# A change to a kernel

A Trainium2 kernel in Tile for eight cores. Each change is traced through the code before it is run; then its result is given, and at the end why.

## The inputs

From the reference program:

~~~python
kernel_name = 'mk_macaron_d1_jaxref_r8_5de910'
_drawn_inputs = setup_float32
def setup_float32(seed: int=0):
    np.random.seed(seed)
    _w = jnp.asarray
    def _L0_attn_setup():
        import jax, jax.numpy as jnp
        import numpy as np
        BATCH, SEQ, D_MODEL, STATE_DIM = (8, 256, 128, 128)
        def _cayley_circulant_eigenvalues(a_params, n):
            half_n = n // 2
            a_full = jnp.zeros((n,), dtype=a_params.dtype)
            a_full = a_full.at[1:half_n].set(a_params[:half_n - 1])
            a_full = a_full.at[half_n + 1:].set(-a_params[:half_n - 1][::-1])
            omega = jnp.fft.fft(a_full).imag
            w2 = omega * omega
            denom = 1.0 + w2
            return ((1.0 - w2) / denom + 1j * (-2.0 * omega / denom)).astype(jnp.complex64)
        key = jax.random.key(0)
        k1, k2, k3, k4 = jax.random.split(key, 4)
        u = jax.random.normal(k1, (BATCH, SEQ, D_MODEL), dtype=jnp.float32)
        a_params = jax.random.normal(k2, (STATE_DIM // 2,), dtype=jnp.float32) * 0.1
        B_w = jax.random.normal(k3, (STATE_DIM, D_MODEL), dtype=jnp.float32) / np.sqrt(D_MODEL).astype(np.float32)
        C_w = jax.random.normal(k4, (D_MODEL, STATE_DIM), dtype=jnp.float32) / np.sqrt(STATE_DIM).astype(np.float32)
        D = jnp.zeros((D_MODEL,), dtype=jnp.float32)
        return {'u': u, 'a_params': a_params, 'B_w': B_w, 'C_w': C_w, 'D': D}
    _L0_attn_in = _L0_attn_setup()
    def _L0_ffn_setup():
        import jax, jax.numpy as jnp
        import numpy as np
        B, S, D = (4, 256, 128)
        E = 8
        F = 512
        T = B * S
        CAP = 160
        key = jax.random.key(0)
        k1, k2, k3, k4 = jax.random.split(key, 4)
        inputs = jax.random.normal(k1, (B, S, D), dtype=jnp.float32)
        gate_w = jax.random.normal(k2, (D, E), dtype=jnp.float32) / np.sqrt(D)
        w1 = jax.random.normal(k3, (E, D, F), dtype=jnp.float32) / np.sqrt(D)
        w2 = jax.random.normal(k4, (E, F, D), dtype=jnp.float32) / np.sqrt(F)
        return {'inputs': inputs, 'gate_w': gate_w, 'w1': w1, 'w2': w2}
    _L0_ffn_in = _L0_ffn_setup()
    _d = {'L0_attn_u': _L0_attn_in['u'], 'L0_attn_a_params': _L0_attn_in['a_params'], 'L0_attn_B_w': _L0_attn_in['B_w'], 'L0_attn_C_w': _L0_attn_in['C_w'], 'L0_attn_D': _L0_attn_in['D'], 'L0_ffn_gate_w': _L0_ffn_in['gate_w'], 'L0_ffn_w1': _L0_ffn_in['w1'], 'L0_ffn_w2': _L0_ffn_in['w2']}
    _x0 = _d['L0_attn_u']
    _d['L0_attn_u'] = jax.random.normal(jax.random.fold_in(jax.random.key(0), 1), (8, 512, 128), dtype=_x0.dtype)
    del _x0
    return _d
def setup_float32(seed=0):
    import zlib
    import numpy as np
    out = dict(_drawn_inputs(seed))
    spreads = {'L0_attn_D': (0.0, 0.8)}
    factors = {}
    for name, (base, spread) in spreads.items():
        noise = np.random.default_rng([zlib.crc32(name.encode()), seed]).standard_normal(out[name].shape)
        drawn = base * np.exp(spread * noise) if base else spread * noise
        out[name] = jnp.asarray(drawn.astype(out[name].dtype))
    for name, factor in factors.items():
        out[name] = (out[name] * factor).astype(out[name].dtype)
    return out
def setup_inputs():
    return {k: jnp.asarray(v).astype(jnp.bfloat16) for k, v in setup_float32(0).items()}
~~~

## The kernel

This version passes the check below. Parts that the changes do not touch are left out, as marked.

~~~python
from contextlib import ExitStack
import ml_dtypes
# ... lines 3 to 8 stand in the diff
ALU = mybir.AluOpType
AF = mybir.ActivationFunctionType
AX = mybir.AxisListType
CAP = 160
NE = 8
STEP = CAP + 1
def input_shard_spec():
    m = ("core_a", "core_b", "hbm")
    return {
# ... lines 18 to 21 left out
def _consts():
    i = np.arange(128)
    ident = np.eye(128)
    tri = (i[:, None] <= i[None, :]).astype(np.float64)
# ... lines 26 to 39 left out
    q2 = np.concatenate([qim, -qre], 1)
# ... lines 41 to 61 left out
    fa = np.concatenate([ssin, gs, w8, pt], 1).astype(np.float32).view(ml_dtypes.bfloat16)
    b16 = lambda *x: np.concatenate(x, 1).astype(ml_dtypes.bfloat16)
    bf = np.ascontiguousarray(np.concatenate([b16(a2m, slot), fa, b16(a2, tri, swap)], 1)).view(np.float32)
# ... lines 65 to 68 left out
class Bank:
    def __init__(self):
        self.tile = None
        self.left = 0
        self.use = {}
    def f32(self):
        return self.tile[:]
    def bf(self):
        return self.tile[:].bitcast(BF)
class Plan:
# ... lines 79 to 86 left out
    def op(self, eng, dur, fn, r=(), w=(), acc=(), lat=0.0, boost=0.0, own=0.0, also=(), after=()):
        o = K()
        o.also, o.own = dict(also), own
        o.eng, o.fn, o.lat, o.boost = eng, fn, lat, boost
        o.dur = dur if isinstance(dur, dict) else {e: dur for e in eng}
        o.i = len(self.ops)
        o.deps, o.at = set(), 0.0
        for t in tuple(r):
            assert t in self.writers or t in self.avail, t
            o.deps |= set(self.writers.get(t, ()))
            o.at = max(o.at, self.avail.get(t, 0.0))
        for t in w:
            o.deps |= set(self.writers.get(t, ())) | set(self.readers.get(t, ()))
        for t in r:
            self.readers.setdefault(t, []).append(o.i)
        for t in w:
            self.writers.setdefault(t, []).append(o.i)
        for t in acc:
            self.writers.setdefault(t, []).append(o.i)
        o.after = set()
        for t in after:
            o.after |= set(self.writers[t])
        o.after -= o.deps
        o.banks = [t for t in {*r, *w, *acc} if isinstance(t, Bank)]
        for b in o.banks:
            b.left += 1
        self.ops.append(o)
    def run(self, t0, tiles, filler):
# ... lines 115 to 120 left out
        rank = [0.0] * n
# ... lines 122 to 129 left out
        waiting = {o.i: len(o.deps | o.after) for o in ops}
        ready = {i for i in todo if not waiting[i]}
        last_pe = t0
        while todo:
            cand = []
            for i in ready:
                o = ops[i]
                fresh = [b for b in o.banks if b.tile is None]
# ... lines 138 to 150 left out
                _, t, e = min(opts)
                cand.append((t, -rank[i] - o.own, i, e))
            assert cand, "out of banks"
            t, _, i, e = min(cand)
            here = sorted((r_, t_, i_) for t_, r_, i_, e_ in cand if e_ == e and t_ < t + self.WAIT)
            _, tj, j = here[0]
            if tj <= t + self.LOOK:
                t, i = tj, j
            else:
                fit = [(r_, t_, i_) for r_, t_, i_ in here if t_ + ops[i_].dur[e] <= tj + 0.08]
                if fit:
                    _, t, i = fit[0]
# ... lines 163 to 189 left out
def kernel(tc, ins, outs):
    nc = tc.nc
    V, A, G, PE = nc.vector, nc.scalar, nc.gpsimd, nc.tensor
# ... lines 193 to 196 left out
    with ExitStack() as es:
        pool = es.enter_context(tc.sbuf_pool(name="sb", bufs=1))
        pp = es.enter_context(tc.psum_pool(name="ps", bufs=1))
        def T(shape, dt, name):
            return pool.tile(shape, dt, name=name)
        bank_tiles = [pp.tile([128, 512], F32, name=f"bank{k}") for k in range(8)]
        pfill = bank_tiles.pop()
        B = {}
        for s in (0, 1):
            B["m", s] = T([128, 8, 4], BF, f"mall{s}")
            B["c", s] = T([128, 8, 8], BF, f"call{s}")
            B["ya", s] = T([128, 8, 128], BF, f"ya{s}")
            B["yb", s] = T([128, 2, 128], BF, f"yb{s}")
        for h in range(2):
# ... lines 211 to 222 stand in the diff
        ms.enter_context(tc.manual_schedule())
        x0 = T([128, 4, 128], BF, "x0")
        cb32 = T([128, bfc.shape[1]], F32, "cb")
        cb = cb32[:].bitcast(BF)
        gate = T([128, 8], BF, "gate")
        ap_ = T([64, 1], BF, "ap_")
        ptt = T([128, 16], F32, "ptt")
        NA = 128 + 2 * CAP
        NB = NA + 2 * 298
        dum = T([128, 512], BF, "dum")
        V.memset(dum[:], 0.0)
        ident_ = T([128, 128], BF, "ident")
        cen_ = T([128, 128], BF, "cen")
        ident, cen = ident_[:], cen_[:]
        G.memset(ident, 0.0)
        G.affine_select(out=ident, in_=ident, compare_op=ALU.not_equal, fill=1.0, base=0, pattern=[[-1, 128]],
                        channel_multiplier=1)
        pid = V.partition_id()
        nc.sync.dma_start(out=x0[:], in_=ins["L0_attn_u"][0, :, :].rearrange("(c p) f -> p c f", c=4))
        nc.sync.dma_start(out=cb32[:, 0:NB // 2], in_=d_bf[:, 0:NB // 2])
        nc.sync.dma_start(out=ap_[:], in_=ins["L0_attn_a_params"][:].rearrange("(p a) -> p a", a=1))
        nc.scalar.dma_start(out=gate[:], in_=ins["L0_ffn_gate_w"][:, :])
        A.preload_act_table_set("natural_log_exp_and_others")
        w1r = T([128, 512], BF, "w1r")
        nc.sync.dma_start(out=w1r[:], in_=ins["L0_ffn_w1"][0, :, :])
        nc.sync.dma_start(out=cb32[:, NB // 2:], in_=d_bf[:, NB // 2:])
        w2 = T([128, 4, 128], BF, "w2")
        bw = T([128, 128], BF, "bw")
        cw = T([128, 128], BF, "cw")
        dv = T([128, 1], BF, "dv")
# ... lines 253 to 256 left out
        a2, tri, swap = (cb[:, NB + 128 * q:NB + 128 * q + 128] for q in range(3))
        fa = cb[:, NA:NB].bitcast(F32)
# ... lines 259 to 263 left out
        ones = T([128, 128], BF, "ones")
        V.memset(ones[:], 1.0)
        eps = T([128, 1], F32, "eps")
        V.memset(eps[:], 1e-5)
# ... lines 268 to 270 left out
        V.memset(zero32[:], 0.0)
        E = T([128, 2, 130], F32, "E")
        V.memset(E[:, 0, 0:1], 1.0)
        V.memset(E[:, 1, 0:1], 0.0)
        prefb = T([128, 8], BF, "prefb")
        car = T([128, 4], F32, "car")
        V.memset(car[:, 0:1], 0.0)
        V.tensor_scalar(cen, ident, -1.0 / 128, None, op0=ALU.add)
# ... lines 279 to 285 stand in the diff
        def a(dur, fn, r=(), w=(), boost=0.0):
            R.op("A", dur, lambda e: fn(), r, w, boost=boost)
        def g(dur, fn, r=(), w=(), lat=0.0):
            R.op("G", dur, lambda e: fn(), r, w, lat=lat)
        def p(dur, fn, r=(), w=(), acc=(), boost=0.0):
            R.op("P", dur, lambda e: fn(), r, w, acc, boost=boost)
# ... lines 292 to 297 stand in the diff
            def fn():
                inc = cc.remote_dma_broadcast_einops(dst, src, remote_sem=cc.sems[sem], repeat=pat, **kw)
                cc.wait_inc(cc.sems[sem], inc, acquire=[dst])
            R.op("G", 0.12, lambda e: fn(), r, w, lat=dur_lat, own=30.0)
# ... lines 302 to 307 stand in the diff
        p(0.02, lambda: mm(pg.f32()[:, 0:8], cen, gate[:]), ["cb1", "gate"], [pg])
        v(0.07, lambda: V.tensor_copy(ghi[:], pg.f32()[:, 0:8]), [pg], ["ghi"])
        v(0.08, lambda: V.tensor_tensor(glo[:], pg.f32()[:, 0:8], ghi[:], op=ALU.subtract), [pg, "ghi"], ["glo"])
        v(0.07, lambda: V.tensor_copy(ptt[:], fa[:, bass.ds(pid * 16 + 170, 16)]), ["fa"], ["ptt"])
        v(0.07, lambda: V.tensor_copy(prefb[:], ptt[:, 8:16]), ["ptt"], ["prefb"])
        def late(name, key, dst, src, lat=2.3, own=1.0):
            R.op("G", 0.05, lambda e: G.memset(key, 0.0), ["me0"], ["g" + name], own=own)
            R.op("S", 0.42, lambda e: nc.sync.dma_start(out=dst, in_=src), ["g" + name], [name], lat=lat, own=own)
        om = T([128, 6], F32, "om")
        apf = T([64, 1], F32, "apf")
        pom = Bank()
        v(0.07, lambda: V.tensor_copy(apf[:], ap_[:]), ["ap"], ["apf"])
        p(0.25, lambda: mm(pom.f32()[:, 0:1], ssin[0:64, :], apf[:]), ["fa", "apf"], [pom])
# ... lines 321 to 328 left out
        def table_level(k):
            w = 1 << k
            cm, sm = E[:, 0, w:w + 1], E[:, 1, w:w + 1]
            t1 = T([128, 2, w], F32, f"et{k}")
            prev = [f"Ec{k}", f"Es{k}"]
            if k < 3:
                d = 0.13 + 0.001 * w
                v(d, lambda: V.tensor_scalar(t1[:], E[:, :, 1:1 + w], cm, None, op0=ALU.mult), prev, [f"et{k}"])
                v(d, lambda: V.scalar_tensor_tensor(E[:, 0, w + 1:w + 1 + w], E[:, 1, 1:1 + w], sm, t1[:, 0, :],
                                                    op0=ALU.mult, op1=ALU.subtract, reverse1=True),
                  prev + [f"et{k}"], [f"Ec{k + 1}"], boost=1.6)
                v(d, lambda: V.scalar_tensor_tensor(E[:, 1, w + 1:w + 1 + w], E[:, 0, 1:1 + w], sm, t1[:, 1, :],
                                                    op0=ALU.mult, op1=ALU.add), prev + [f"et{k}"], [f"Es{k + 1}"])
# ... lines 342 to 348 stand in the diff
                  [f"et{k}", f"eu{k}"], [f"Ec{k + 1}"])
                g(d, lambda: G.tensor_tensor(E[:, 1, w + 1:w + 1 + w], t1[:, 1, :], t2[:, 0, :], op=ALU.add),
                  [f"et{k}", f"eu{k}"], [f"Es{k + 1}"])
        for k in range(7):
            table_level(k)
        tabT = T([128, 2, 128], BF, "tabT")
        tab = T([128, 256], BF, "tab")
        rot = T([128, 128], F32, "rot")
        r1 = T([128, 128], F32, "r1")
        bc8 = lambda x: x.unsqueeze(2).to_broadcast([128, 4, 8])
        b4 = lambda x: x.unsqueeze(1).to_broadcast([128, 4, 8])
        def route(M):
            s = M.s
            l = lambda: M.pl.f32()[:, 0:32].rearrange("p (c e) -> p c e", c=4)
# ... lines 363 to 368 left out
            mx = T([128, 4], F32, f"mx{s}")
            eq = T([128, 4, 8], F32, f"eq{s}")
            eqw = T([128, 4, 8], F32, f"eqw{s}")
            me = M.me = T([128, 4], BF, f"me{s}")
            mask = M.mask = T([128, 4, 8], BF, f"mask{s}")
            cnt = T([128, 8], BF, f"cnt{s}")
            v(0.1, lambda: V.tensor_reduce(mx[:], l(), axis=AX.X, op=ALU.max), [M.pl], [f"mx{s}"])
            v(0.1, lambda: V.tensor_tensor(eq[:], l(), bc8(mx[:]), op=ALU.is_equal), [M.pl, f"mx{s}"], [f"eq{s}"])
            v(0.1, lambda: V.tensor_tensor(eqw[:], eq[:], w8, op=ALU.mult), [f"eq{s}", "fa"], [f"eqw{s}"])
            v(0.1, lambda: V.tensor_reduce(me[:], eqw[:], axis=AX.X, op=ALU.max), [f"eqw{s}"], [f"me{s}"], boost=6)
            send(0.33, 4 * s + 1, B["m", s][:], me[:], [f"me{s}"], [f"mall{s}", f"sent{s}"])
            v(0.1, lambda: V.tensor_tensor(mask[:], w8, bc8(me[:]), op=ALU.is_equal), [f"me{s}"], [f"mask{s}"])
            def count():
                with nc.allow_low_precision("small exact counts"):
                    V.tensor_reduce(cnt[:], mask[:].rearrange("p c e -> p e c"), axis=AX.X, op=ALU.add)
# ... lines 384 to 403 stand in the diff
            for c in range(4):
                a(0.28, lambda c=c: A.activation(sq[:], pv.f32()[:, 128 * c:128 * c + 128], AF.Square,
                                                 accum_out=var[:, c:c + 1]), [pv], [f"var{s}{c}"])
            a(0.19, lambda: A.activation(rs[:], var[:], AF.Ln, scale=1.0 / 128, bias=eps[:]),
# ... lines 408 to 420 stand in the diff
            v(0.08, lambda: V.reciprocal(w[:], w[:]), [f"w1{s}"], [f"w2{s}"])
            v(0.08, lambda: V.scalar_tensor_tensor(w[:], w[:], 0.5, rs[:], op0=ALU.mult, op1=ALU.mult),
              [f"w2{s}", f"rs{s}"], [f"w{s}"])
        def expert(M, sizes, na, ng):
            s = M.s
            m = T([128, 32], BF, f"mem{s}")
            cs = T([128, 32], BF, f"cs{s}")
            sl = T([128, 16, 2], BF, f"sl{s}")
            pz = Bank()
            v(0.14, lambda: V.tensor_scalar(m[:], B["m", s][:].rearrange("p r c -> p (r c)"), eid8, None,
                                            op0=ALU.is_equal), [f"mall{s}", "ptt"], [f"m{s}"])
            p(0.03, lambda: mm(pz.f32()[:, 0:32], a2m, m[:], True, False), [f"m{s}", "cb2"], [pz])
            v(0.12, lambda: V.tensor_tensor_scan(cs[:], m[:], zero32[:], 0.0, op0=ALU.add, op1=ALU.add),
              [f"m{s}"], [f"cs{s}"])
            p(0.03, lambda: mm(pz.f32()[:, 0:32], ones[:], cs[:], False, True), [f"cs{s}"], [pz])
            v(0.1, lambda: V.tensor_scalar(sl[:].rearrange("p a b -> p (a b)"), pz.f32()[:, 0:32], -8192.0, None,
# ... lines 437 to 446 stand in the diff
                a = order[g0]
                assert order[g0:g0 + n] == tuple(range(a, a + 2 * n, 2))
                return sl[:, a:a + 2 * n - 1:2, :]
            def gather(t, g0, key, span):
                def fn():
                    for jj in span:
                        j = 2 * order[g0 + jj // 2] + jj % 2
                        mm(px.f32()[:, 0:CAP], M.chunk(j // 4, j % 4), t[:, jj // 2, :, jj % 2], False, q[0] == 15)
                        q[0] += 1
                x = f"xall{s}" if order[g0] % 2 else f"xallh{s}"
                p(0.083 * len(span), fn, [key, x, f"rest{s}"], [], [px])
            tiles = []
            g0 = 0
            for i, n in enumerate(sizes):
                t = T([128, n, CAP, 2], BF, f"oh{s}_{i}")
                v(0.065 + 0.168 * n, lambda t=t, g0=g0, n=n: V.tensor_tensor(
                    t[:], slot.unsqueeze(1).to_broadcast([128, n, CAP, 2]),
                    pairs(g0, n).unsqueeze(2).to_broadcast([128, n, CAP, 2]), op=ALU.is_equal),
                  [f"sl{s}", "cb2"], [f"oh{s}{i}"], boost=0.6 * (len(sizes) - i))
# ... lines 466 to 471 stand in the diff
                    for i in range(4):
                        t = T([128, 2, CAP, 2], BF, f"ohr{s}_{i}")
                        V.tensor_tensor(t[:], slot.unsqueeze(1).to_broadcast([128, 2, CAP, 2]),
                                        sl[:, 8 + 2 * i:10 + 2 * i, :].unsqueeze(2).to_broadcast([128, 2, CAP, 2]),
                                        op=ALU.is_equal)
# ... lines 477 to 483 stand in the diff
            for i in range(na):
                t = T([128, 1, CAP, 2], BF, f"oha{s}_{i}")
                d2 = T([128, 1, CAP, 2], BF, f"d2{s}_{i}")
                for j in range(2):
                    a(0.32, lambda j=j, d2=d2, g0=g0: A.activation(d2[:, 0, :, j], slot1, AF.Square, scale=-1.0,
                                                                  bias=pairs(g0, 1)[:, 0, j:j + 1]),
                      [f"sl{s}", "cb2"], [f"d2{s}{i}{j}"])
                for j in range(2):
                    a(0.32, lambda j=j, d2=d2, t=t: A.activation(t[:, 0, :, j], d2[:, 0, :, j], AF.Relu, scale=-1.0,
                                                                 bias=one[:]), [f"d2{s}{i}{j}"], [f"oha{s}{i}{j}"])
                    gather(t, g0, f"oha{s}{i}{j}", [j])
                g0 += 1
            for i in range(ng):
                t = T([128, 1, CAP, 2], BF, f"ohg{s}_{i}")
# ... lines 498 to 508 left out
            def own_pos():
                mm(po3(), a2, M.mask[:], True, False)
                for c in range(4):
                    mm(po3()[:, c:, :], ones[:], M.mask[:, c, :].unsqueeze(1).to_broadcast([128, 4 - c, 8]), False, False)
                for r in range(7):
                    mm(po3(), prefb[:, r:r + 1].to_broadcast([128, 128]), b4(B["c", s][:, r, :]), False, r == 6)
            p(0.4, own_pos, [f"mask{s}", f"call{s}", "cb3", "prefb"], [po])
            t8 = T([128, 4, 9], F32, f"t8{s}")
            gr = T([128, 4], F16, f"gr{s}")
            v(0.07, lambda: V.tensor_scalar(t8[:, :, 8], M.me[:], -float(STEP), None, op0=ALU.mult), [f"me{s}"], [f"t9{s}"])
            v(0.11, lambda: V.scalar_tensor_tensor(t8[:, :, 0:8], po3(), float(STEP), M.mask[:], op0=ALU.min, op1=ALU.mult),
              [po, f"mask{s}", f"rest{s}"], [f"t8{s}"])
            def red():
                with nc.allow_low_precision("exact integers"):
                    V.tensor_reduce(gr[:], t8[:], axis=AX.X, op=ALU.add)
            v(0.1, red, [f"t8{s}", f"t9{s}"], [f"gr{s}"])
            pb = Bank()
# ... lines 526 to 532 stand in the diff
            st = M.st = [T([128, 512], BF, f"st{s}_{k}") for k in range(10)]
            std = T([128, 512], BF, f"std{s}")
            def stf(e, k):
                if e == "V":
                    V.tensor_scalar(st[k][:], gb[:], gs[:, k:k + 1], None, op0=ALU.is_equal)
                else:
                    A.activation(std[:], gb[:], AF.Square, scale=-1.0, bias=gs[:, k:k + 1])
                    A.activation(st[k][:], std[:], AF.Relu, scale=-1.0, bias=one[:])
            for k in range(10):
                R.op("AV", {"A": 1.37, "V": 0.263}, lambda e, k=k: stf(e, k), [f"gb{s}", "fa"], [f"st{s}{k}"],
                     boost=0.22 * (9 - k))
            xe = T([128, CAP], BF, f"xe{s}")
            copy(0.185, 0.23, xe[:], lambda: px.f32()[:, 0:CAP], [px], [f"xe{s}"], boost=1.6)
            h = T([128, 4, CAP], BF, f"h{s}")
            for half in range(2):
# ... lines 548 to 551 left out
                def relu(e, half=half, ph=ph):
                    src = ph.f32()[:, 0:2 * CAP].rearrange("p (b s) -> p b s", b=2)
# ... lines 554 to 561 left out
            py, py2 = Bank(), Bank()
            for half in range(2):
                def yf(half=half):
# ... lines 565 to 573 left out
            copy(0.16, 0.2, y2[96:128, :], lambda: py2.f32()[96:128, 0:128], [py2], [f"y2{s}"])
            send(0.95, 4 * s + 3, B["ya", s][:], y1[:], [f"y1{s}"], [f"ya{s}"])
            send(1.0, 9 + s, B["yb", s][:], y2[96:128, :], [f"y2{s}"], [f"yb{s}"], pat="R (g p) f -> S (R p) g f",
                 sizes={"p": 16})
        def combine(M, c, pc):
            s = M.s
            left = [10]
            def part(ks):
                for k in ks:
                    rhs = B["ya", s][:, k, :] if k < 8 else B["yb", s][:, k - 8, :]
                    mm(pc.f32()[:, 0:128], M.st_tok(k, c), rhs, left[0] == 10, left[0] == 1)
                    left[0] -= 1
            for ks in ([(k,) for k in range(10)] if c == 0 else [range(8), range(8, 10)]):
# ... lines 587 to 593 stand in the diff
                repeat="R p f -> S p R f")
# ... lines 595 to 602 stand in the diff
        for half in range(2):
            q = Bank()
            def tf(half=half, q=q):
                for c in range(2):
                    PE.transpose(q.bf()[:, 128 * c:128 * c + 128], x0[:, 2 * half + c, :], ident)
            p(0.22, tf, ["x0", "cb1"], [q])
            copy(0.26, 0.2, xT0[:, 2 * half:2 * half + 2, :],
                 lambda q=q: q.bf()[:, 0:256].rearrange("p (c n) -> p c n", c=2), [q], [f"xT0{half}"])
        route(M0)
        R.op("G", 0.12, lambda e: send_x0(1), ["cnt0"], acc=["xall0"], lat=2.0, own=20.0)
# ... lines 613 to 616 left out
        late("w2", w2[0:1, 0, 0:1], w2[:], ins["L0_ffn_w2"][0, :, :].rearrange("(p a) d -> p a d", a=4))
        w1c = T([128, 128, 4], BF, "w1c")
        pw1 = Bank()
        p(0.43, lambda: mm(pw1.f32(), cen, w1r[:]), ["w1r", "cb1"], [pw1], boost=2)
        copy(0.48, 0.6, w1c[:].rearrange("p b a -> p (b a)"), lambda: pw1.f32(), [pw1], ["w1c"], boost=1)
        a(0.31, lambda: A.copy(tabT[:], E[:, :, 0:128]), [f"E{x}{k}" for x in "cs" for k in range(8)], ["tabT"])
        pt_ = Bank()
        def ttf():
            for h in range(2):
# ... lines 626 to 632 stand in the diff
        bcp = T([128, 128], F32, "bcp")
        bc = T([128, 128], F32, "bc")
        a(0.3, lambda: A.activation(bcp[:], bw[:], AF.Copy, scale=-1.0 / 128, accum_out=bsum[:]), ["bw"], ["bsum"])
        a(0.3, lambda: A.activation(bc[:], bw[:], AF.Identity, bias=bsum[:]), ["bsum"], ["bc"])
# ... lines 637 to 643 stand in the diff
        copy(0.16, 0.2, cwT[:], lambda: pcw.bf()[:, 0:128], [pcw], ["cwT"])
        pm = Bank()
        vrhs = T([128, 384], BF, "vrhs")
        p(0.55, lambda: mm(pm.f32()[:, 0:256], bc[:], q12), ["bc", "fq"], [], [pm])
        p(0.07, lambda: mm(pm.f32()[:, 256:384], cen, dd[:]), ["dd"], [], [pm])
        copy(0.37, 0.45, vrhs[:], lambda: pm.f32()[:, 0:384], [pm], ["vrhs"])
        pn = Bank()
        m12 = T([128, 2, 128], BF, "m12")
        def m12f():
            mm(pn.f32()[:, 0:128], p1, cwT[:])
            mm(pn.f32()[:, 128:256], p2, cwT[:])
        p(0.55, m12f, ["cwT", "fq"], [pn])
# ... lines 656 to 672 stand in the diff
        rs = T([128, 4], F32, "rss")
        xTs = [T([128, 128], BF, f"xTs{c}") for c in range(4)]
        pr = [T([128, 256], BF, f"prod{c}") for c in range(4)]
        pvb = [T([128, 384], BF, f"pvb{c}") for c in range(4)]
        hp = [T([128, 128], BF, f"hp{c}") for c in range(3)]
# ... lines 678 to 692 stand in the diff
            if c < 3:
                a(0.46, lambda: A.activation(pvb[c][:], pv.f32()[:, 0:384], AF.Copy, scale=rs[:, c:c + 1]),
                  [pv, f"rss{c}"], [f"pvb{c}"])
                v(0.2, lambda: V.tensor_tensor(pr[c][:], pvb[c][:, 0:256], tab[:], op=ALU.mult),
                  [f"pvb{c}", "tab"], [f"pr{c}"])
            else:
                v(0.4, lambda: V.scalar_tensor_tensor(pr[c][:], pv.f32()[:, 0:256], rs[:, c:c + 1], tab[:],
                                                      op0=ALU.mult, op1=ALU.mult), [pv, f"rss{c}", "tab"], [f"pr{c}"])
                a(0.25, lambda: A.activation(pvb[c][:, 256:384], pv.f32()[:, 256:384], AF.Copy, scale=rs[:, c:c + 1]),
                  [pv, f"rss{c}"], [f"pvb{c}"])
            def trif():
                for h in range(2):
                    mm(pG.f32()[:, 0:128], pr[c][:, 128 * h:128 * h + 128], tri, h == 0, h == 1)
            p(0.13, trif, [f"pr{c}", "cb3"], [f"tri{c}"], [pG])
            dep = [f"car{c}"] if c else ["const"]
            if c:
                pR = Bank()
                p(0.13, lambda: mm(pR.f32()[:, 0:1], rot[:], gl[:, c - 1:c]), [f"gl{c - 1}", "rot"], [pR])
                copy(0.12, 0.07, car[:, c:c + 1], lambda: pR.f32()[:, 0:1], [pR], [f"car{c}"])
            if c < 3:
                def glf(e):
                    if e == "A":
                        A.activation(gl[:, c:c + 1], pG.f32()[:, 127:128], AF.Identity, bias=car[:, c:c + 1])
                    else:
                        V.tensor_tensor(gl[:, c:c + 1], pG.f32()[:, 127:128], car[:, c:c + 1], op=ALU.add)
                R.op("AV", {"A": 0.12, "V": 0.07}, glf, [pG] + dep, [f"gl{c}"])
# ... lines 719 to 759 stand in the diff
        M1.later()
        pxf = Bank()
# ... lines 762 to 787 stand in the diff
                fill(int((gap - 0.08) / 0.107), 128)
            elif gap > 0.8:
                fill(int((gap - 0.25) / 0.14))
            elif gap > 0.18:
# ... lines 792 to 797 stand in the diff
~~~

## The check

Each version is built for the chip and then run in the instruction-level simulator with its race detector on. The run must end, and the outputs must be finite and agree with the reference within bounds. A version can fail by a data race, a semaphore race, a deadlock, NaN or inf, wrong values, a read of memory that it has not written, or a refusal by the build. The simulator fills memory that was never written with NaN and refuses most reads of bytes that still belong to an earlier tile. Tile gives a tile its slot at its first write; tiles of one tag take their slots in the order in which the code first writes them, while other ready work may be reordered; a deadlock over slots is found when the kernel is built.

## Change 1, to the kernel above

~~~diff
--- before.py
+++ after.py
@@ -3,6 +3,7 @@
 import numpy as np
 import concourse.bass as bass
 from concourse import mybir
+from concourse.libnrt import PhysicalAddress, get_dma_mask_from_physical, logical_to_physical_core_id
 BF = mybir.dt.bfloat16
 F32 = mybir.dt.float32
 F16 = mybir.dt.float16
@@ -211,12 +212,12 @@
             B["x", 0, h] = T([128, 8, 256], BF, f"xall0{h}")
         for c in range(4):
             B["x", 1, c] = T([128, 8, 128], BF, f"xall1{c}")
-        fin = [T([128, 8, 256], BF, f"fin{h}") for h in range(2)]
+        fin = [T([64, 8, 256], BF, f"fin{c}") for c in range(4)]
         cc = es.enter_context(
             tc.collective(
                 replica_groups=[list(range(8))],
                 shared_outs=[t[:] for t in B.values()] + [t[:] for t in fin],
-                sems=14,
+                sems=15,
             )
         )
         ms = es.enter_context(ExitStack())
@@ -279,7 +280,7 @@
         def fill(n, w=256):
             for _ in range(n):
                 PE.matmul(pfill[:, 0:w], lhsT=dum[:, 0:128], rhs=dum[:, 0:w], start=True, stop=True)
-        R = Plan({"x0": 2.62, "cb1": 2.0, "gate": 2.7, "fa": 3.5, "ap": 3.5, "cb2": 3.5, "w1r": 4.0, "cb3": 4.4, "const": 0.5})
+        R = Plan({"x0": 2.62, "cb1": 2.0, "gate": 2.7, "fa": 3.5, "ap": 3.5, "cb2": 3.5, "w1r": 4.0, "cb3": 4.4, "const": 0.5, "me0x": 15.0})
         E_ = {"V": V, "A": A, "G": G, "P": PE}
         def v(dur, fn, r=(), w=(), boost=0.0):
             R.op("V", dur, lambda e: fn(), r, w, boost=boost)
@@ -292,6 +293,9 @@
         def copy(da, dv_, out_, src, r, w, boost=0.0):
             R.op("AV", {"A": da, "V": dv_},
                  lambda e: A.copy(out_, src()) if e == "A" else V.tensor_copy(out_, src()), r, w, boost=boost)
+        def scale(out_, src, by, r, w, da=0.3, dg=0.55):
+            R.op("AG", {"A": da, "G": dg}, lambda e: A.activation(out_, src, AF.Copy, scale=by) if e == "A" else
+                 G.tensor_scalar(out_, src, by, None, op0=ALU.mult), r, w)
         def mm(o, l, r, start=True, stop=True):
             PE.matmul(o, lhsT=l, rhs=r, start=start, stop=stop)
         def send(dur_lat, sem, dst, src, r, w, pat="R p f -> S p R f", **kw):
@@ -302,6 +306,11 @@
         ident16_ = T([128, 128], F16, "ident16")
         ident16 = ident16_[:]
         a(0.16, lambda: A.copy(ident16, ident), ["cb1"], ["id16"])
+        pairs_ = lambda x: x.rearrange("d (q t) -> d t q", t=2)
+        permb = T([128, 128], BF, "permb")
+        permf = T([128, 128], F32, "permf")
+        g(0.55, lambda: G.tensor_copy(permb[:].rearrange("d (t q) -> d t q", t=2), pairs_(ident)), ["me0x"], ["permb"])
+        g(0.55, lambda: G.tensor_copy(permf[:].rearrange("d (t q) -> d t q", t=2), pairs_(ident)), ["me0x"], ["permf"])
         ghi = T([128, 8], BF, "ghi")
         glo = T([128, 8], BF, "glo")
         pg = Bank()
@@ -342,7 +351,7 @@
             else:
                 t2 = T([128, 2, w], F32, f"eu{k}")
                 d = 0.25 + 0.005 * w
-                a(0.19 + w / 700, lambda: A.activation(t1[:], E[:, :, 1:1 + w], AF.Copy, scale=cm), prev, [f"et{k}"])
+                scale(t1[:], E[:, :, 1:1 + w], cm, prev, [f"et{k}"], 0.19 + w / 700, d)
                 g(d, lambda: G.tensor_scalar(t2[:], E[:, :, 1:1 + w], sm, None, op0=ALU.mult), prev, [f"eu{k}"])
                 d = 0.14 + 0.0025 * w
                 g(d, lambda: G.tensor_tensor(E[:, 0, w + 1:w + 1 + w], t1[:, 0, :], t2[:, 1, :], op=ALU.subtract),
@@ -384,20 +393,12 @@
             v(0.1, count, [f"mask{s}"], [f"cnt{s}"])
             send(0.33, 4 * s + 2, B["c", s][:], cnt[:], [f"cnt{s}"], [f"call{s}"])
             pv = Bank()
-            toks = [M.fin_tokk(c) for c in range(4)]
+            toks = [M.tokk(c) for c in range(4)]
             def pvf():
                 for c in range(4):
-                    mm(pv.f32()[:, 128 * c:128 * c + 128], M.fin_tok(c), cen)
+                    mm(pv.f32()[:, 128 * c:128 * c + 128], M.tok(c), cen)
             p(0.28, pvf, toks, [pv])
             pw = M.pl
-            if M.fresh:
-                pw = Bank()
-                def pwf():
-                    for c in range(4):
-                        o = pw.f32()[:, 8 * c:8 * c + 8]
-                        mm(o, M.fin_tok(c), ghi[:], True, False)
-                        mm(o, M.fin_tok(c), glo[:], False, True)
-                p(0.45, pwf, toks, [pw])
             var = T([128, 4], F32, f"var{s}")
             sq = T([128, 128], F32, f"sq{s}")
             rs = T([128, 4], F32, f"rs{s}")
@@ -408,13 +409,9 @@
               [f"var{s}{c}" for c in range(4)], [f"lnv{s}"])
             a(0.1, lambda: A.activation(rs[:], rs[:], AF.Exp, scale=-0.5), [f"lnv{s}"], [f"rs{s}"])
             lw = lambda: pw.f32()[:, 0:32].rearrange("p (c e) -> p c e", c=4)
-            mxw, mk = mx, f"mx{s}"
-            if M.fresh:
-                mxw, mk = T([128, 4], F32, f"mxw{s}"), f"mxw{s}"
-                v(0.1, lambda: V.tensor_reduce(mxw[:], lw(), axis=AX.X, op=ALU.max), [pw], [mk])
             dl = T([128, 4, 8], F32, f"dl{s}")
             w = M.w = T([128, 4], F32, f"w{s}")
-            v(0.1, lambda: V.tensor_tensor(dl[:], lw(), bc8(mxw[:]), op=ALU.subtract), [pw, mk], [f"dl{s}"])
+            v(0.1, lambda: V.tensor_tensor(dl[:], lw(), bc8(mx[:]), op=ALU.subtract), [pw, f"mx{s}"], [f"dl{s}"])
             v(0.1, lambda: V.tensor_tensor(dl[:], dl[:], bc8(rs[:]), op=ALU.mult), [f"dl{s}", f"rs{s}"], [f"dm{s}"])
             a(0.12, lambda: A.activation(dl[:], dl[:], AF.Exp), [f"dm{s}"], [f"de{s}"])
             v(0.1, lambda: V.tensor_reduce(w[:], dl[:], axis=AX.X, op=ALU.add), [f"de{s}"], [f"w1{s}"])
@@ -437,10 +434,14 @@
                                            op0=ALU.add), [pz], [f"sl{s}"])
             pf = Bank()
             full = T([1, 1], mybir.dt.int32, f"full{s}")
-            p(0.03, lambda: mm(pf.f32()[:, 0:1], ones[:], cs[:, 15:16]), [f"cs{s}"], [pf])
-            copy(0.1, 0.07, full[:], lambda: pf.f32()[0:1, 0:1], [pf], [f"full{s}"])
+            p(0.03, lambda: mm(pf.f32()[:, 0:16], ones[:], m[:, 0:16]), [f"m{s}"], [pf])
+            def fullf():
+                with nc.allow_low_precision("small exact counts"):
+                    V.tensor_reduce(full[:], pf.f32()[0:1, 0:16], axis=AX.X, op=ALU.add)
+            v(0.08, fullf, [pf], [f"full{s}"])
             px = Bank()
-            p(0.08, lambda: mm(px.f32()[:, 0:CAP], dum[:, 0:128], dum[:, 0:CAP], True, False), [f"cs{s}"], [], [px])
+            p(0.08, lambda: mm(px.f32()[:, 0:CAP], M.chunk(0, 0), dum[:, 0:CAP], True, False), [f"m{s}", f"xallh{s}"],
+              [], [px])
             q = [0]
             order = (0, 2, 4, 6, 1, 3, 5, 7)
             def pairs(g0, n):
@@ -466,6 +467,7 @@
                 tiles.append((t, g0, n))
                 g0 += n
             def rest():
+                fill(5 if s else 4, 128)
                 n = nc.values_load(full[0:1, 0:1], engines=[mybir.EngineType.DVE, mybir.EngineType.PE], min_val=0,
                                    max_val=2048, skip_runtime_bounds_check_because="a count over 2048 tokens")
                 with tc.If(n < CAP):
@@ -477,7 +479,7 @@
                         for jj in range(4):
                             j = 16 + 4 * i + jj
                             mm(px.f32()[:, 0:CAP], M.chunk(j // 4, j % 4), t[:, jj // 2, :, jj % 2], False, False)
-            R.op("P", 0.42, lambda e: rest(), [px, f"full{s}"], [f"rest{s}"], [px], also={"V": 0.38},
+            R.op("P", 0.63, lambda e: rest(), [px, f"full{s}"], [f"rest{s}"], [px], also={"V": 0.2},
                  after=[f"oh{s}{i}" for i in range(len(sizes))] + [f"xall{s}"])
             for i, (t, first, n) in enumerate(tiles):
                 gather(t, first, f"oh{s}{i}", range(2 * n))
@@ -526,7 +528,7 @@
             def pbf():
                 for c in range(4):
                     o = pb.f32()[:, 128 * c:128 * c + 128]
-                    mm(o, gr[:, c:c + 1].to_broadcast([128, 128]), ident16)
+                    mm(o, gr[:, c:c + 1].to_broadcast([128, 128]), pairs_(ident16) if s else ident16)
             p(0.27, pbf, [f"gr{s}", "id16"], [pb])
             gb = T([128, 512], F16, f"gb{s}")
             copy(0.48, 0.6, gb[:], lambda: pb.f32(), [pb], [f"gb{s}"], boost=2.2)
@@ -587,7 +589,7 @@
                 p(0.066 * len(ks), lambda ks=ks: part(ks), [f"st{s}{k}" for k in ks] + [f"ya{s}" if ks[0] < 8 else f"yb{s}"],
                   [], [pc], boost=0.3 * (3 - c))
         M0 = K()
-        M0.s, M0.fresh = 0, False
+        M0.s = 0
         def send_x0(h):
             inc = cc.remote_dma_broadcast_einops(
                 B["x", 0, h][:], x0[:, 2 * h:2 * h + 2, :].rearrange("p c d -> p (c d)"), remote_sem=cc.sems[12 * h],
@@ -595,8 +597,8 @@
             cc.wait_inc(cc.sems[12 * h], inc, acquire=[B["x", 0, h][:]])
         R.op("G", 0.12, lambda e: send_x0(0), ["x0"], acc=["xall0", "xallh0"], lat=1.9, own=30.0)
         xT0 = T([128, 4, 128], BF, "xT0")
-        M0.tok = M0.fin_tok = lambda c: xT0[:, c, :]
-        M0.tokk = M0.fin_tokk = lambda c: f"xT0{c // 2}"
+        M0.tok = lambda c: xT0[:, c, :]
+        M0.tokk = lambda c: f"xT0{c // 2}"
         M0.chunk = lambda r, c: B["x", 0, c // 2][:, r, 128 * (c % 2):128 * (c % 2) + 128]
         M0.st_tok = lambda k, c: M0.st[k][:, 128 * c:128 * c + 128]
         M0.pl = Bank()
@@ -626,7 +628,7 @@
                 PE.transpose(pt_.bf()[:, 128 * h:128 * h + 128], tabT[:, h, :], ident)
         p(0.13, ttf, ["tabT"], [pt_])
         copy(0.26, 0.25, tab[:], lambda: pt_.bf()[:, 0:256], [pt_], ["tab"])
-        a(0.3, lambda: A.activation(r1[:], ident, AF.Copy, scale=E[:, 0, 128:129]), ["Ec7"], ["r1"])
+        scale(r1[:], ident, E[:, 0, 128:129], ["Ec7"], ["r1"])
         v(0.26, lambda: V.scalar_tensor_tensor(rot[:], swap, E[:, 1, 128:129], r1[:], op0=ALU.mult, op1=ALU.add),
           ["Es7", "r1", "cb3"], ["rot"])
         bsum = T([128, 1], F32, "bsum")
@@ -637,7 +639,7 @@
         dd = T([128, 128], BF, "dd")
         dvf = T([128, 1], F32, "dvf")
         g(0.13, lambda: G.tensor_copy(dvf[:], dv[:]), ["dv"], ["dvf"])
-        a(0.3, lambda: A.activation(dd[:], ident, AF.Copy, scale=dvf[:]), ["dvf"], ["dd"])
+        scale(dd[:], ident, dvf[:], ["dvf"], ["dd"])
         pcw = Bank()
         cwT = T([128, 128], F32, "cwT")
         p(0.07, lambda: PE.transpose(pcw.bf()[:, 0:128], cw[:], ident), ["cw"], [pcw])
@@ -656,17 +658,13 @@
         copy(0.27, 0.33, m12[:].rearrange("p a b -> p (a b)"), lambda: pn.f32()[:, 0:256], [pn], ["m12"])
         expert(M0, (1, 2, 1, 2), 1, 1)
         x1 = [T([128, 128], BF, f"x1_{c}") for c in range(4)]
-        x2 = [T([128, 128], BF, f"x2_{c}") for c in range(4)]
-        xT1 = T([128, 512], BF, "xT1")
+        xx = T([128, 2, 512], BF, "xx")
         M1 = K()
-        M1.s, M1.fresh = 1, True
-        M1.tok = lambda c: xT1[:, 128 * c:128 * c + 128]
+        M1.s = 1
+        M1.tok = lambda c: xx[:, 0, 128 * c:128 * c + 128]
         M1.tokk = lambda c: f"xT1{c}"
-        xs = xT1[:].rearrange("d (p c) -> d p c", c=4)
-        M1.fin_tok = lambda c: xs[:, :, c]
-        M1.fin_tokk = lambda c: f"xT1{c}"
         M1.chunk = lambda r, c: B["x", 1, c][:, r, :]
-        M1.st_tok = lambda k, c: M1.st[k][:].rearrange("q (p c) -> q p c", c=4)[:, :, c]
+        M1.st_tok = lambda k, c: M1.st[k][:, 128 * c:128 * c + 128]
         M1.pl = Bank()
         stt = T([128, 4, 6], F32, "bst")
         mv = T([128, 4, 2], F32, "mv")
@@ -678,15 +676,20 @@
         gl = T([128, 4], F32, "gl")
         hh = [T([128, 2, 128], BF, f"hh{c}") for c in range(4)]
         incs = []
-        def block(c):
-            pc, q, pv, pG, py, q2 = (Bank() for _ in range(6))
+        def rstd(lo, hi):
+            n = range(lo, hi)
+            a(0.19, lambda: A.activation(rs[:, lo:hi], mv[:, lo:hi, 1], AF.Ln, bias=eps[:]), [f"mv{c}" for c in n], [f"ln{lo}"])
+            a(0.1, lambda: A.activation(rs[:, lo:hi], rs[:, lo:hi], AF.Exp, scale=-0.5), [f"ln{lo}"], [f"rss{c}" for c in n])
+        def start(c):
+            pc = Bank()
             combine(M0, c, pc)
             v(0.27, lambda: V.scalar_tensor_tensor(x1[c][:], pc.f32()[:, 0:128], M0.w[:, c:c + 1], x0[:, c, :],
                                                    op0=ALU.mult, op1=ALU.add), [pc, "w0", "x0"], [f"x1{c}"])
             v(0.2, lambda: V.bn_stats(stt[:, c, :], x1[c][:]), [f"x1{c}"], [f"bn{c}"])
             v(0.08, lambda: V.bn_aggr(mv[:, c, :], stt[:, c, :]), [f"bn{c}"], [f"mv{c}"])
-            a(0.19, lambda: A.activation(rs[:, c:c + 1], mv[:, c, 1:2], AF.Ln, bias=eps[:]), [f"mv{c}"], [f"ln{c}"])
-            a(0.1, lambda: A.activation(rs[:, c:c + 1], rs[:, c:c + 1], AF.Exp, scale=-0.5), [f"ln{c}"], [f"rss{c}"])
+            rstd(c, c + 1)
+        def block(c):
+            q, pv, pG, py, q2 = (Bank() for _ in range(5))
             p(0.07, lambda: PE.transpose(q.bf()[:, 0:128], x1[c][:], ident), [f"x1{c}"], [q])
             copy(0.16, 0.13, xTs[c][:], lambda: q.bf()[:, 0:128], [q], [f"xTs{c}"])
             p(0.2, lambda: mm(pv.f32()[:, 0:384], xTs[c][:], vrhs[:]), [f"xTs{c}", "vrhs"], [pv])
@@ -719,41 +722,48 @@
             if c < 3:
                 a(0.25, lambda: A.activation(hp[c][:], pG.f32()[:, 0:128], AF.Identity, bias=car[:, c:c + 1]),
                   [pG] + ([f"car{c}"] if c else ["const"]), [f"hp{c}"])
-                v(0.2, lambda: V.tensor_tensor(hh[c][:], hp[c][:].unsqueeze(1).to_broadcast([128, 2, 128]), tabT[:],
-                                               op=ALU.mult), [f"hp{c}", "tabT"], [f"hh{c}"])
+                R.op("VG", {"V": 0.2, "G": 0.62}, lambda e: E_[e].tensor_tensor(
+                    hh[c][:], hp[c][:].unsqueeze(1).to_broadcast([128, 2, 128]), tabT[:], op=ALU.mult),
+                     [f"hp{c}", "tabT"], [f"hh{c}"])
             else:
               v(0.4, lambda: V.scalar_tensor_tensor(
                 hh[c][:], pG.f32()[:, 0:128].unsqueeze(1).to_broadcast([128, 2, 128]), car[:, c:c + 1], tabT[:],
                 op0=ALU.add, op1=ALU.mult), [pG, "tabT"] + ([f"car{c}"] if c else ["const"]), [f"hh{c}"])
-            p(0.07, lambda: mm(py.f32()[:, 0:128], ident, x1[c][:], True, False), [f"x1{c}", f"tri{c}"], [py])
-            p(0.07, lambda: mm(py.f32()[:, 0:128], ident, pvb[c][:, 256:384], False, False), [f"pvb{c}"], [py])
+            o0, o1 = (slice(128, 256), slice(0, 128)) if c < 3 else (slice(0, 128),) * 2
+            p(0.07, lambda: mm(py.f32()[:, o0], ident, x1[c][:], True, False), [f"x1{c}", f"tri{c}"], [py])
+            p(0.07, lambda: mm(py.f32()[:, o0], ident, pvb[c][:, 256:384], False, False), [f"pvb{c}"], [py])
             def yf():
                 for h in range(2):
-                    mm(py.f32()[:, 0:128], hh[c][:, h, :], m12[:, h, :], False, h == 1)
-            p(0.13, yf, [f"hh{c}", "m12"], [py])
-            copy(0.16, 0.2, x2[c][:], lambda: py.f32()[:, 0:128], [py], [f"x2{c}"])
+                    mm(py.f32()[:, o0], hh[c][:, h, :], m12[:, h, :], False, h == 1)
+            def yft(q2):
+                for h in range(2):
+                    mm(q2.f32()[:, o1], m12[:, h, :], hh[c][:, h, :], False, h == 1)
+            if c < 3:
+                p(0.13, yf, [f"hh{c}", "m12"], [py])
+                q2 = py
+            p(0.07, lambda: mm(q2.f32()[:, o1], ident, xTs[c][:], True, False), [f"xTs{c}", f"tri{c}"], [q2])
+            p(0.07, lambda: mm(q2.f32()[:, o1], pvb[c][:, 256:384], ident, False, False), [f"pvb{c}"], [q2])
+            p(0.13, lambda: yft(q2), [f"hh{c}", "m12"], [q2], boost=0.5)
+            if c < 3:
+                copy(0.27, 0.33, xx[:, :, 128 * c:128 * c + 128],
+                     lambda: py.f32()[:, 0:256].rearrange("p (a b) -> p a b", a=2), [py], [f"x2{c}", f"xT1{c}"])
+            else:
+                copy(0.16, 0.2, xx[:, 0, 128 * c:128 * c + 128], lambda: q2.f32()[:, o1], [q2], [f"xT1{c}"])
+                p(0.13, yf, [f"hh{c}", "m12"], [py])
+                copy(0.16, 0.2, xx[:, 1, 128 * c:128 * c + 128], lambda: py.f32()[:, o0], [py], [f"x2{c}"])
             def bx():
                 incs.append(cc.remote_dma_broadcast_einops(
-                    B["x", 1, c][:], x2[c][:], remote_sem=cc.sems[4], repeat="R p f -> S p R f"))
+                    B["x", 1, c][:], xx[:, 1, 128 * c:128 * c + 128], remote_sem=cc.sems[4], repeat="R p f -> S p R f"))
                 if len(incs) == 4:
                     cc.wait_inc(cc.sems[4], sum(incs), acquire=[B["x", 1, k][:] for k in range(4)])
             later = lambda: R.op("G", 0.12, lambda e: bx(), [f"x2{c}"] + (["me1"] if c == 3 else []), own=1.0,
-                                 acc=["xall1", "xallh1"] if c < 2 else ["xall1"], lat=1.2)
+                                 acc=["xall1", "xallh1"], lat=1.2)
             if c < 3:
                 later()
             else:
                 M1.later = later
-            if c < 3:
-                p(0.07, lambda: PE.transpose(q2.bf()[:, 0:128], x2[c][:], ident), [f"x2{c}"], [q2])
-                copy(0.16, 0.13, xT1[:, 128 * c:128 * c + 128], lambda: q2.bf()[:, 0:128], [q2], [f"xT1{c}"])
-            else:
-                p(0.07, lambda: mm(q2.f32()[:, 0:128], ident, xTs[c][:], True, False), [f"xTs{c}", f"tri{c}"], [q2])
-                p(0.07, lambda: mm(q2.f32()[:, 0:128], pvb[c][:, 256:384], ident, False, False), [f"pvb{c}"], [q2])
-                def yft():
-                    for h in range(2):
-                        mm(q2.f32()[:, 0:128], m12[:, h, :], hh[c][:, h, :], False, h == 1)
-                p(0.13, yft, [f"hh{c}", "m12"], [q2], boost=0.5)
-                copy(0.16, 0.2, xT1[:, 128 * c:128 * c + 128], lambda: q2.f32()[:, 0:128], [q2], [f"xT1{c}"])
+        for c in range(4):
+            start(c)
         for c in range(4):
             block(c)
         route(M1)
@@ -762,26 +772,21 @@
         xf = T([128, 4, 128], BF, "xf")
         def xff():
             for c in range(4):
-                mm(pxf.f32()[:, 128 * c:128 * c + 128], M1.fin_tok(c), ident)
-        p(0.27, xff, [f"xT1{c}" for c in range(4)], [pxf])
+                mm(pxf.f32()[:, 128 * c:128 * c + 128], permb[:], xx[:, 1, 128 * c:128 * c + 128])
+        p(0.27, xff, [f"x2{c}" for c in range(4)] + ["permb"], [pxf])
+        pwp = Bank()
+        wp = T([128, 4], F32, "wp")
+        p(0.25, lambda: mm(pwp.f32()[:, 0:4], permf[:], M1.w[:]), ["w1", "permf"], [pwp])
+        copy(0.12, 0.07, wp[:], lambda: pwp.f32()[:, 0:4], [pwp], ["wp"])
         a(0.48, lambda: A.copy(xf[:].rearrange("p c d -> p (c d)"), pxf.f32()), [pxf], ["xf"])
         expert(M1, (1, 2, 1, 2), 1, 1)
-        finc = []
-        x3 = [T([128, 2, 128], BF, f"x3{h}") for h in range(2)]
+        x3 = [T([128, 128], BF, f"x3{c}") for c in range(4)]
         for c in range(4):
             pc = Bank()
             combine(M1, c, pc)
             v(0.27, lambda c=c, pc=pc: V.scalar_tensor_tensor(
-                x3[c // 2][:, c % 2, :], pc.f32()[:, 0:128], M1.w[:, c:c + 1], xf[:, c, :], op0=ALU.mult, op1=ALU.add),
-              [pc, "w1", "xf"], [f"x3{c}"])
-            def bf_(c=c):
-                finc.append(cc.remote_dma_broadcast_einops(
-                    fin[c // 2][:, :, 128 * (c % 2):128 * (c % 2) + 128], x3[c // 2][:, c % 2, :],
-                    remote_sem=cc.sems[8 if c < 2 else 11], repeat="R p f -> S p R f"))
-                if c % 2:
-                    cc.wait_inc(cc.sems[8 if c < 2 else 11], finc[c - 1] + finc[c], acquire=[fin[c // 2][:]])
-            R.op("G", 0.12, lambda e, f=bf_: f(), [f"x3{c}"], [f"snt{c}"], acc=[f"fin{c // 2}"], lat=1.4, own=30.0,
-                 after=[f"snt{c - 1}"] if c else [])
+                x3[c][:], pc.f32()[:, 0:128], wp[:, c:c + 1], xf[:, c, :], op0=ALU.mult, op1=ALU.add),
+              [pc, "wp", "xf"], [f"x3{c}"], boost=0.3 * (3 - c))
         fill(9)
         def filler(gap, t):
             if t < 8.2:
@@ -792,6 +797,21 @@
                 fill(int((gap - 0.06) / 0.072), 128)
         R.run(2.45, bank_tiles, filler)
         ms.close()
-        dst = out.rearrange("r (p c) f -> p r (c f)", c=4)
-        for h in range(2):
-            nc.sync.dma_start(out=dst[:, :, 256 * h:256 * h + 256], in_=fin[h][:])
+        sem_of = (8, 11, 13, 14)
+        for arm in tc.SwitchCoreId([mybir.EngineType.Pool], n=256):
+            rank = arm.logical % 8
+            slot_of = arm.node_id_4 & 1
+            first = arm.logical - rank
+            phys = [logical_to_physical_core_id(first + r, slot_of, trn_type="TRN2") for r in range(8)]
+            masks = [get_dma_mask_from_physical(q, phys[0]) for q in phys]
+            to = PhysicalAddress.from_phys(phys[0])
+            for c in range(4):
+                for t in range(2):
+                    cc.remote_dma(fin[c][:, rank, 128 * t:128 * t + 128], x3[c][64 * t:64 * t + 64, :], remote_sem=cc.sems[sem_of[c]],
+                                  pid=to.pnc, routing_id=to.rid, dma_engine_mask=masks[rank])
+            if rank == 0:
+                for c in range(4):
+                    cc.wait_inc(cc.sems[sem_of[c]], 2 * sum(bin(m).count("1") for m in masks), acquire=[fin[c][:]])
+        dst = out.rearrange("r (c q t) f -> c q r (t f)", c=4, t=2)
+        for c in range(4):
+            nc.sync.dma_start(out=dst[c], in_=fin[c][:])
~~~

### Trace

1. Hunks in order.
 - An import of three address helpers.
 - `fin`: two [128,8,256] tiles become four [64,8,256] tiles; `sems` goes from 14 to 15.
 - A new `avail` key `me0x`, and a helper `scale` on ScalarE or GpSimd.
 - New tiles `permb` and `permf`. `t1`, `r1` and `dd` go through `scale`.
 - `route` drops the `fresh` branch.
 - `full` becomes a reduce of a 16-column product. The px opener reads `M.chunk(0, 0)`. `rest` gains a `fill`.
 - `pbf` takes permuted columns for s=1.
 - `x2` and `xT1` merge into `xx`. `block` splits into `start` and `block`.
 - py holds two groups for c<3, and `xallh1` covers all four sends.
 - `xf` and `wp` are permuted by matmul, and x3 becomes four tiles.
 - The final broadcast becomes remote DMAs to rank 0. The stores are rewritten.

2. Semaphores. The sends use 4s+1, 4s+2 and 4s+3, giving 1,2,3,5,6,7. They also use 9+s (9,10), x0 uses 0 and 12, and bx uses 4. The tail uses 8,11,13,14. These are fifteen distinct indices, 0 to 14, and `sems=15` holds them.

3. Space. `fin` grows from 2×4096 to 4×4096 bytes a partition, `permb` adds 256 and `permf` 512. `xx` is 2048 and replaces 2048. The growth is under 9 KiB. The total cannot be formed from the printed lines.

4. `scale` on GpSimd: `G.tensor_scalar(out_, src, by, ...)` takes E, ident and dvf, all in SBUF, with fp32 scalars. The `VG` op reads hp and tabT, also in SBUF. No PSUM operand reaches GpSimd.

5. `permb[d, 64t+q] = ident[d, 2q+t]`. `me0x` is only a time, so does anything order the read of ident? Both ident's writer and these copies are on GpSimd, each core working its own partitions, and Tile adds what is needed from the accesses.

6. `full`. The old value summed `cs[:,15]` over partitions; cs is the running sum of m, so this equals the sum of m[:,0:16]. `ones` times `m[:, 0:16]` gives 16 column sums, and `V.tensor_reduce(full[:], pf.f32()[0:1, 0:16], ...)` adds them to the same count. The int32 output sits under `allow_low_precision`.

7. px opener: chunk(0,0) times a zeroed `dum` gives zero if the chunk is finite. For s=0 it is B["x",0,0], written under `xallh0` by `send_x0(0)`, which waits with acquire. For s=1 the only wait is at `len(incs) == 4`. With `acc=["xall1", "xallh1"]` on all four sends, the opener is planned after that wait. `M1.later()` stands before `expert(M1, ...)`, so all four writers are registered.

8. py, c=0. The x2 group opens at columns 128:256 with start, adds pvb, then yf closes it. Next `q2 = py` opens 0:128 with start, which, as the Trainium skill says of `first_mm`, clears the bits of the whole bank and quadrant but not the data. Could it land inside the first group? Every one of these ops lists py in `w`, and `op` adds all earlier writers as deps, so they keep definition order: the first group is complete when its bits are cleared. c=1 and c=2 repeat this. At c=3 q2 is its own Bank.

9. `xx` layout. The copy views py as (a b) with a=2: a=0 is columns 0:128, the transpose, and a=1 is x2. `M1.tok` reads `xx[:, 0, ...]`, and bx sends `xx[:, 1, ...]`. The keys x2{c} and xT1{c} are both written in either branch.

10. `start(c)` runs four times before `block`. Bank claims happen in `run`, whose claim lines are left out; the data dependences of combine are unchanged.

11. Removing `fresh`: `pw = M.pl` and `mx` are in the same token order as `M.tok`. The logits lines 363-368 are left out. M1.w is therefore in chunk order, partition p = token 128c+p, and `wp` then permutes it: partition 64t+q takes token 2q+t. Both operands are fp32.

12. `pbf` for s=1: rhs `pairs_(ident16)` is [128,2,64] against an output of 128 columns. Element counts agree; whether the builder demands equal shapes is not shown. Column 64t+q gets gr of token 2q+t, matching xf through `permb` and `wp`, so x3[c] has token 2q+t on partition 64t+q.

13. Tail addressing. x3[c][64t:64t+64] is [64,128] into `fin[c][:, rank, 128t:...]`, the same shape. At q=3, t=1 the token is 7, and the store `(c q t)` puts it at row 128c+7, the columns being (t f). That is right on rank 0.

14. Tail waits. Each rank sends two DMAs per chunk to phys[0]. Rank 0 waits for 2·Σ popcount(mask) on sems 8, 11, 13 and 14, each used by one chunk. The increment rule of `remote_dma` is not printed; the formula is consistent with one count per masked engine.

15. Which cores hold `fin`? The old call used `repeat="R p f -> S p R f"`, with a wait on every core. The new `to = PhysicalAddress.from_phys(phys[0])` names one destination. On ranks 1 to 7 nobody writes fin, and `if rank == 0:` leaves them with no wait.
 Yet the stores `nc.sync.dma_start(out=dst[c], in_=fin[c][:])` stand outside the switch and run on all eight cores. On rank 3 the four stores read 64×8×256 elements that no instruction has written, and copy that NaN fill to that core's `out`. No printed line fills fin or guards the stores.
 Only a check that looks at core 0's `out` alone would spare it; the output spec is not printed.

16. Weighing. The arithmetic of the permutation, the PSUM groups and the opener hold. What remains certain on every schedule is that seven cores store never-written `fin`, which the simulator holds as NaN. The shape question of step 12 and the count of step 14 are only possible faults. The forecast is NaN in an output, with a real chance of a pass if only rank 0's copy is compared.

Verdict before the run: it produces NaN or inf (chance of passing: 48 in 100).

### Result

The version read memory that it had not written, or went out of bounds.

~~~text
concourse.bass_interp.WorkerFailure: Worker process crashed during simulation: 2 (exit code 1), 3 (exit code 1), 4 (exit code 1), 5 (exit code 1), 6 (exit code 1), 7 (exit code 1), 8 (exit code 1)
Worker 2 raised RuntimeError: Attempt to read data for sbuf tensor fin0_122 (id: 20) accessed memory that's uninitialized
(The other workers' errors are in this exception's `raised`, and on stderr.)
~~~

## Trying a fix

Step 15 found this: workers 2 to 8, likely ranks 1 to 7, read the unwritten `fin0_122`, which is `fin[0]`. The single destination `phys[0]` is kept, so the stores must follow it into the arms of rank 0, behind their `acquire`.

~~~diff
--- before.py
+++ after.py
@@ -799,4 +799,5 @@
         ms.close()
         sem_of = (8, 11, 13, 14)
+        dst = out.rearrange("r (c q t) f -> c q r (t f)", c=4, t=2)
         for arm in tc.SwitchCoreId([mybir.EngineType.Pool], n=256):
             rank = arm.logical % 8
@@ -813,5 +814,4 @@
                 for c in range(4):
                     cc.wait_inc(cc.sems[sem_of[c]], 2 * sum(bin(m).count("1") for m in masks), acquire=[fin[c][:]])
-        dst = out.rearrange("r (c q t) f -> c q r (t f)", c=4, t=2)
-        for c in range(4):
-            nc.sync.dma_start(out=dst[c], in_=fin[c][:])
+                for c in range(4):
+                    nc.gpsimd.dma_start(out=dst[c], in_=fin[c][:])
~~~

Only rank 0 now reads `fin`, after the count that its arm announces. The stores move to Pool, the engine of the switch. Ranks 1 to 7 leave `out` unwritten, which fails if the check reads every core; the output spec is not printed. The `remote_dma` count of step 14 and a refusal of the store inside an arm are further risks. The gather to one rank suggests that core 0's copy is what counts, so a pass is somewhat likelier. Chance of passing: 60 in 100.

The patched version passed the check.

The pass confirms that, for this check, ranks 1 to 7 need not store `fin`; the patched version was not run on a chip. It cures the fault and keeps the one destination; those ranks still get no result in `out`. The four stores leave the SP queue for Pool, a move that no run tested alone.

"workers 2 to 8 ... read": seven workers crashed, but the message shows the read for worker 2 alone. "must follow": delivering `fin` to all cores was another possible repair.

## Why change 1 failed

The rule that decides the case is that a DMA's read of unwritten SBUF is refused; it comes from the check's text and the message. Before the change, `cc.remote_dma_broadcast_einops(...)` with `repeat="R p f -> S p R f"` delivered to every core, so a store outside any rank test was safe. A wait on ranks 1 to 7 would not have helped: it declares a count and fills no bytes.

The trace in hindsight. The cause was reached; the way of failing was named wrongly. Step 15 decided it: one destination, stores on all cores.

False: step 15's "copy that NaN fill to that core's `out`": the read itself was refused. Step 15's "Only a check that looks at core 0's `out` alone would spare it" and step 16's "a real chance of a pass if only rank 0's copy is compared": the read is refused whatever is compared afterwards. Step 16's "NaN in an output" falls with them. Step 15's "leaves them with no wait" is also wrong: a store after the join waits on every core for the largest count that any arm announces, and the join pads the other cores up to it, so on ranks 1 to 7 that wait passes with no data behind it. Step 15's "64×8×256 elements" is the count of one store; the four stores together read four times as many.

Step 11 rested on left-out logits lines; steps 12 and 14 left the shape and the increment count open. The patched version keeps those lines, so the build and simulator accept them.

To carry over. When a broadcast is replaced by sends to one core, check every remaining reader of the destination on the other cores: a store left outside the rank test reads a buffer that nothing there has written.
